# A change to a kernel

A Trainium2 kernel in raw Bass. Each change is traced through the code before it is run; then its result is given, and at the end why.

## The inputs

From the reference program:

~~~python
kernel_name = 'mk_gps_d2_gnn_r32_a1f4c3'
~~~

The reference program's inputs, by name, type and shape:

~~~text
x: float32 [3125, 256]
src: int32 [53125]
dst: int32 [53125]
L0_gnn_eps_down: float32 []
L0_gnn_W1_down: float32 [256, 64]
L0_gnn_lng_down: float32 [64]
L0_gnn_lnb_down: float32 [64]
L0_gnn_W2_down: float32 [64, 256]
L0_gnn_eps_up: float32 []
L0_gnn_W1_up: float32 [256, 64]
L0_gnn_lng_up: float32 [64]
L0_gnn_lnb_up: float32 [64]
L0_gnn_W2_up: float32 [64, 256]
L0_gnn_ln1_g: float32 [256]
L0_gnn_ln1_b: float32 [256]
L0_gnn_ln2_g: float32 [256]
L0_gnn_ln2_b: float32 [256]
L0_gnn_dir_emb: float32 [2, 256]
L0_mix_Wqkv: float32 [768, 256]
L0_mix_ln1_g: float32 [256]
L0_mix_ln1_b: float32 [256]
L0_mix_W1: float32 [256, 256]
L0_mix_b1: float32 [256]
L0_mix_W2: float32 [256, 256]
L0_mix_b2: float32 [256]
L0_mix_ln2_g: float32 [256]
L0_mix_ln2_b: float32 [256]
L0_ffn_gamma: float32 [256]
L0_ffn_beta: float32 [256]
L0_ffn_Wr: float32 [256, 8]
L0_ffn_br: float32 [8]
L0_ffn_W1: float32 [8, 256, 512]
L0_ffn_b1: float32 [8, 512]
L0_ffn_W2: float32 [8, 512, 256]
L0_ffn_b2: float32 [8, 256]
L1_gnn_W1: float32 [256, 256]
L1_gnn_b1: float32 [256]
L1_gnn_W2: float32 [256, 256]
L1_gnn_att_src: float32 [256]
L1_gnn_att_dst: float32 [256]
L1_gnn_b2: float32 [256]
L1_mix_Wq: float32 [256, 256]
L1_mix_Wkv: float32 [512, 256]
L1_mix_Wproj: float32 [256, 256]
L1_mix_bproj: float32 [256]
L1_ffn_gate_w: float32 [256, 16]
L1_ffn_gate_b: float32 [16]
L1_ffn_w1: float32 [16, 256, 512]
L1_ffn_w2: float32 [16, 256, 512]
L1_ffn_w3: float32 [16, 512, 256]
~~~

## The kernel

This version passes the check below. Parts that the changes do not touch are left out, as marked.

~~~python
from contextlib import ExitStack
import concourse.bass as bass
from concourse import mybir
F32 = mybir.dt.float32
BF16 = mybir.dt.bfloat16
F16 = mybir.dt.float16
I32 = mybir.dt.int32
ALU = mybir.AluOpType
ACT = mybir.ActivationFunctionType
AX = mybir.AxisListType
NODES = 3125
EDGES = 53125
C = 256
KC = C // 128
ROWS = 125
TILES = NODES // ROWS
GROUP = 5
GROUPS = TILES // GROUP
# ... lines 19 to 24 left out
WINS = NODES // WIN
# ... lines 26 to 33 left out
START = 1
# ... lines 35 to 37 left out
def rows_dma(eng, out, in_, sem):
    eng.dma_start(out[0:DMA_ROWS], in_[0:DMA_ROWS]).then_inc(sem, 16)
    eng.dma_start(out[DMA_ROWS:ROWS], in_[DMA_ROWS:ROWS]).then_inc(sem, 16)
# ... lines 41 to 46 left out
    def sb(self, name, shape, dt=F32):
        return self.stack.enter_context(self.nc.sbuf_tensor(f"{self.stage}_{name}", list(shape), dt))
# ... lines 49 to 80 left out
def transpose_group(nc, K, rows, banks):
    for k in range(KC):
        for u in range(GROUP):
            out = banks[k][:, u * ROWS:(u + 1) * ROWS] if u < 4 else banks[2][:, k * ROWS:(k + 1) * ROWS]
            last = nc.tensor.transpose(out, rows[:, u, k * 128:(k + 1) * 128], K.ident_f[0:ROWS, 0:ROWS])
    return last
# ... lines 87 to 90 left out
        last = nc.scalar.activation(dst[:, k, 4 * ROWS:GROWS], banks[2][:, k * ROWS:(k + 1) * ROWS], fn, **more)
# ... lines 92 to 101 left out
def two_by_two(eng, count, body):
    with eng.Fori(0, count // 2) as i:
        body(i * 2, 0, i)
        body(i * 2 + 1, 1, i)
    body(count - 1, 0, count // 2)
def overlapped(eng, count, early, late):
    for step in early:
        step(0, 0)
    with eng.Fori(0, count // 2) as i:
        late(i * 2, 0, lambda k: early[k](i * 2 + 1, 1))
        late(i * 2 + 1, 1, lambda k: early[k](i * 2 + 2, 0))
    late(count - 1, 0, lambda k: None)
# ... lines 114 to 132 left out
def front(nc, K, stage, D, w_y, y_width, w_kv, w_q, y_scale):
    with ExitStack() as st:
# ... lines 135 to 146 left out
        ps_t = [m.ps(f"ps_t{i}") for i in range(3)]
# ... lines 148 to 153 left out
        t_done, xt_ready, y_done, y_used, kv_done, kv_read, kv_exp, key_ready, key_used = (
            m.sem(n) for n in ("t_done", "xt_ready", "y_done", "y_used", "kv_done", "kv_read", "kv_exp",
# ... lines 156 to 168 left out
        def _(dve):
# ... lines 170 to 178 left out
            def normalise(g, b):
                dve.wait_ge(std_ready, g + 1 + START)
                nc.vector.reciprocal(rstd[:], std[:])
                dve.drain()
                dve.wait_ge(t_done, g + START)
                dve.wait_ge(xn_saved, g + START)
                for u in range(GROUP):
                    last = nc.vector.tensor_scalar(xn[:, u, :], K.X[:, g * GROUP + u, :], mv[:, u, 0:1],
                                                   rstd[:, u:u + 1], ALU.subtract, ALU.mult)
                last.then_inc(xn_ready, 1)
            def group(g, b, then):
                for u in range(GROUP):
                    t = g * GROUP + u
                    dve.wait_ge(y_done, t + 1 + START)
                    y = ps_y[u % 2][0:ROWS, 0:y_width]
                    if y_scale is None:
                        nc.vector.tensor_scalar(K.Y[:, t, 0:y_width], y, 0.0, None, ALU.add).then_inc(y_used, 1)
                    else:
                        nc.vector.tensor_scalar(K.Y[:, t, 0:y_width], y, y_scale[:, bass.ds(t, 1)], None,
                                                ALU.mult).then_inc(y_used, 1)
                    dve.wait_ge(kv_exp, t + 1 + START)
                    nc.vector.scalar_tensor_tensor(key[:, u % 2, :], e_kv[:, u % 2, :], 1.0, r_kv[:, u % 2, :],
                                                   ALU.min, ALU.add).then_inc(key_ready, 1)
                    if u < 2:
                        then(u)
                dve.drain()
                tiles = bass.ds(g * GROUP, GROUP)
                split3(dve, nc, K.Y[:, tiles, 0:y_width], y_rest[:],
                       [K.Yp[:, tiles, i * y_width:(i + 1) * y_width] for i in range(3)])
                dve.wait_ge(q_read, g + 2 + START)
                for h in range(KC):
                    last = nc.vector.scalar_tensor_tensor(K.QT[:, h, bass.ds(g * GROWS, GROWS)],
                                                          e_q[:, h, :], 1.0, r_q[:, h, :], ALU.min, ALU.add)
                last.then_inc(q_used, 1)
# ... lines 213 to 220 left out
        def _(pool):
            with pool.Fori(0, GROUPS) as g:
                pool.wait_ge(xn_ready, g + 1 + START)
                nc.gpsimd.tensor_copy(K.XN[:, bass.ds(g * GROUP, GROUP), :], xn[:]).then_inc(xn_saved, 1)
        @block.scalar
        def _(act):
# ... lines 227 to 229 left out
            def transposed(g, b):
                act.wait_ge(t_done, g + 1 + START)
                copy_transposed(nc, xt[b], ps_t).then_inc(xt_ready, 1)
            def group(g, b, then):
                for u in range(GROUP):
                    t = g * GROUP + u
                    act.wait_ge(kv_done, t + 1 + START)
                    act.wait_ge(key_ready, (t if u == 0 else t - 1) + START)
                    act.wait_ge(key_used, (t if u == 0 else t - 1) + START)
                    nc.scalar.activation(e_kv[:, u % 2, :], ps_kv[u % 2][0:ROWS, 0:C], ACT.Exp)
                    nc.scalar.activation(r_kv[:, u % 2, :], ps_kv[u % 2][0:ROWS, 0:C], ACT.Relu)
                    nc.scalar.activation(val[:, u % 2, :, 0:128],
                                         ps_kv[u % 2][0:ROWS, C:2 * C].rearrange("p (k f) -> p k f", k=KC),
                                         ACT.Copy).then_inc(kv_exp, 1)
                    if u == 1:
                        then(0)
                    if u == 3:
                        then(1)
                act.wait_ge(q_done, g + 1 + START)
                act.wait_ge(q_used, g + START)
                for dst, fn in ((e_q, ACT.Exp), (r_q, ACT.Relu)):
                    last = copy_transposed(nc, dst, ps_t, fn)
                last.then_inc(q_read, 1)
            overlapped(act, GROUPS, (root, transposed), group)
        @block.tensor
        def _(pe):
# ... lines 256 to 264 left out
            def transposes(g, b):
                pe.wait_ge(xn_ready, g + 1 + START)
                pe.wait_ge(q_read, g + START)
                transpose_group(nc, K, xn, ps_t).then_inc(t_done, 1)
            def transposed(g, b):
                pe.wait_ge(xt_ready, g + 1 + START)
            def group(g, b, then):
                for u in range(GROUP):
                    t = g * GROUP + u
                    cols = slice(u * ROWS, (u + 1) * ROWS)
                    pe.wait_ge(y_used, (t if u == 0 else t - 1) + START)
                    for k in range(KC):
                        last = nc.tensor.matmul(ps_y[u % 2][0:ROWS, 0:y_width], xt[b][:, k, cols], wy[:, k, :],
                                                start=(k == 0), stop=(k == KC - 1))
                    last.then_inc(y_done, 1)
                    pe.wait_ge(kv_exp, (t if u == 0 else t - 1) + START)
                    for k in range(KC):
                        last = nc.tensor.matmul(ps_kv[u % 2][0:ROWS, :], xt[b][:, k, cols], wkv[:, k, :],
                                                start=(k == 0), stop=(k == KC - 1))
                    last.then_inc(kv_done, 1)
                    if u:
                        key_value_sum(g, u - 1)
                    if u == 3:
                        then(0)
                then(1)
                for h in range(KC):
                    last = matmul_group(nc, ps_t, h, lambda k: wq[:, k, h * 128:(h + 1) * 128], xt[b])
                last.then_inc(q_done, 1)
                key_value_sum(g, GROUP - 1)
            overlapped(pe, GROUPS, (transposes, transposed), group)
            last = zero_bank(nc, K, acc, KC * 129, start=False)
            last.then_inc(sum_done, 1)
def mix_tail_l0(nc, K, D):
    with ExitStack() as st:
# ... lines 299 to 309 left out
        ps_t = [m.ps(f"ps_t{i}") for i in range(3)]
# ... lines 311 to 314 left out
        x1_ready, t_done, x1t_ready, h_done, ht_ready, o_done, o_used = (
            m.sem(n) for n in ("x1_ready", "t_done", "x1t_ready", "h_done", "ht_ready", "o_done", "o_used"))
# ... lines 317 to 326 left out
        def _(pool):
            with pool.Fori(0, GROUPS) as g:
                pool.wait_ge(a_done, g * GROUP + START)
                nc.gpsimd.tensor_copy(qt[:], K.QT[:, :, bass.ds(g * GROWS, GROWS)]).then_inc(qt_ready, 1)
        @block.vector
        def _(dve):
            def bc(n):
                return vec[:, n, :].unsqueeze(1).broadcast_to([ROWS, GROUP, C])
            def normalise(g, src, out, n):
                layer_norm_stats(dve, nc, lambda u: src[:, u, :], stats, mv, var_eps,
                                 GROUP).then_inc(var_ready[n], 1)
                dve.wait_ge(std_ready[n], g + 1 + START)
                nc.vector.reciprocal(rstd[:], std[:])
                dve.drain()
                for u in range(GROUP):
                    nc.vector.tensor_scalar(out[:, u, :], src[:, u, :], mv[:, u, 0:1], rstd[:, u:u + 1],
                                            ALU.subtract, ALU.mult)
                dve.drain()
                nc.vector.tensor_tensor(out[:], out[:], bc(2 * n), ALU.mult)
                dve.drain()
                return nc.vector.tensor_tensor(out[:], out[:], bc(2 * n + 1), ALU.add)
            def attention(g, b):
                for u in range(GROUP):
# ... lines 350 to 356 left out
                    for k in range(KC):
                        last = nc.vector.tensor_tensor(
                            att[:, u, k * 128:(k + 1) * 128].rearrange("p (a d) -> p a d", d=HD),
                            a[:, k, 0:128].rearrange("p (a d) -> p a d", d=HD),
                            den[:, u, k, :].unsqueeze(2).broadcast_to([ROWS, HPB, HD]), ALU.mult)
                    last.then_inc(a_used, 1)
                dve.drain()
                nc.vector.tensor_tensor(att[:], att[:], K.XN[:, bass.ds(g * GROUP, GROUP), :], ALU.add)
                dve.drain()
                normalise(g, att, x1[b], 0).then_inc(x1_ready, 1)
            def mlp(g, b, then):
                then(0)
# ... lines 369 to 375 left out
                normalise(g, att, x1[b], 1)
                dve.drain()
                nc.vector.tensor_tensor(K.X[:, bass.ds(g * GROUP, GROUP), :],
                                        K.X[:, bass.ds(g * GROUP, GROUP), :], x1[b][:], ALU.add)
            dve.wait_ge(w_in, 8 * 16 + START)
            overlapped(dve, GROUPS, (attention,), mlp)
        @block.scalar
        def _(act):
# ... lines 384 to 386 left out
            def mlp(g, b, then):
                act.wait_ge(t_done, g + 1 + START)
                copy_transposed(nc, x1t, ps_t).then_inc(x1t_ready, 1)
                then(0)
                act.wait_ge(h_done, g + 1 + START)
                copy_transposed(nc, ht, ps_t, ACT.Gelu, b1).then_inc(ht_ready, 1)
                root(g, 1)
            act.wait_ge(w_in, 8 * 16 + START)
            overlapped(act, GROUPS, (lambda g, b: root(g, 0),), mlp)
        @block.tensor
        def _(pe):
# ... lines 398 to 407 left out
            def mlp(g, b, then):
                pe.wait_ge(x1_ready, g + 1 + START)
                pe.wait_ge(ht_ready, g + START)
                transpose_group(nc, K, x1[b], ps_t).then_inc(t_done, 1)
                then(0)
                pe.wait_ge(x1t_ready, g + 1 + START)
                for h in range(KC):
                    last = matmul_group(nc, ps_t, h, lambda k: w1[:, k, h * 128:(h + 1) * 128], x1t)
# ... lines 416 to 425 left out
            overlapped(pe, GROUPS, (attention,), mlp)
def build_adjacency(nc, K, D):
    with ExitStack() as st:
# ... lines 429 to 449 left out
        row = m.sb("row", (1, 2, WINS))
# ... lines 451 to 460 left out
        ps_t = [m.ps(f"ps_t{i}", (128, 1024), BF16) for i in range(4)]
        e_in, made, span_ready, spread, table_ready = (
            m.sem(n) for n in ("e_in", "made", "span_ready", "spread", "table_ready"))
        keyed, one_ready, more_ready, more_used, win_done, win_read, t_done, t_read, stored, tile_used = (
            m.sem(n) for n in ("keyed", "one_ready", "more_ready", "more_used", "win_done", "win_read", "t_done", "t_read",
# ... lines 466 to 468 left out
        def _(sp):
# ... lines 470 to 472 left out
            def store(t, b, i):
# ... lines 474 to 476 left out
                rows_dma(sp, K.adj[bass.ds(t, 1)].rearrange("t p n -> (t p) n"),
                         adj[b][:].rearrange("p t d -> p (t d)"), stored)
                sp.wait_ge(t_read, t + 1 + START)
                rows_dma(sp, K.adj_t[bass.ds(t, 1)].rearrange("t p n -> (t p) n"), adj_t[b][:], stored)
            two_by_two(sp, TILES, store)
# ... lines 482 to 497 left out
        def _(dve):
# ... lines 499 to 504 left out
            v.tensor_scalar(off[:], src_f[:], 0.5, 1.0 / ROWS, ALU.add, ALU.mult)
# ... lines 506 to 510 left out
            v.scalar_tensor_tensor(off[:], hi[:], float(ROWS), src_f[:], ALU.mult, ALU.is_gt)
# ... lines 512 to 516 left out
            v.scalar_tensor_tensor(low, hi[:], -float(ROWS), src_f[:], ALU.mult, ALU.add)
            v.scalar_tensor_tensor(key, dst_f[:], float(TILES), hi[:], ALU.mult, ALU.add)
# ... lines 519 to 522 left out
            v.tensor_scalar(rank_down[:], chunk_no[:], -1.0, float(CHUNK_ROWS), ALU.mult, ALU.add)
# ... lines 524 to 528 left out
            v.tensor_tensor(here[:], here[:], here2[:], ALU.mult)
            dve.drain()
            for q in range(4):
                v.tensor_scalar(span[:, 0, q, :], here[:, q, :], rank_up[:, q:q + 1], None, ALU.mult)
                last = v.tensor_scalar(span[:, 1, q, :], here[:, q, :], rank_down[:, q:q + 1], None, ALU.mult)
# ... lines 534 to 537 left out
            v.tensor_scalar(row[:, 0, :], ends[:, 1, :], -1.0, float(CHUNK_ROWS), ALU.mult, ALU.add)
            dve.drain()
            v.tensor_scalar(row[:, 0, :], row[:, 0, :], float(CHUNKS), None, ALU.min)
            dve.drain()
            v.tensor_tensor(row[:, 1, :], ends[:, 0, :], row[:, 0, :], ALU.subtract)
            dve.drain()
            v.tensor_copy(table[:, 0:WINS], row[:, 0, :])
            v.tensor_reduce(most_chunks[:], row[:, 1, :], AX.X, ALU.max)
# ... lines 546 to 551 left out
            def tile(t, b, i):
                for w in range(WPT):
                    win, half = t * WPT + w, (b * WPT + w) % 2
                    first = dve.value_load(table[:, bass.ds(win, 1)], min_val=0, max_val=CHUNKS)
                    dve.wait_ge(win_done, win + 1 + START)
                    v.tensor_scalar(key_here[half][:], key_all[:, bass.ds(first, FIXED)],
                                    win_key[:, bass.ds(win, 1)], None, ALU.subtract).then_inc(keyed, 1)
                    v.tensor_tensor(one_s[half][:], K.number_row[:, None, 0:ROWS].to_broadcast((CH, FIXED, ROWS)),
                                    low_all[:, bass.ds(first, FIXED)][:, :, None].to_broadcast((CH, FIXED, ROWS)),
# ... lines 561 to 565 left out
                    with dve.Fori(0, more) as n:
                        dve.wait_ge(more_used, win * more + n + 1 + START)
                        v.tensor_scalar(more_s[:], K.number_row[:, 0:ROWS],
                                        low_all[:, bass.ds(first + n + FIXED, 1)], None, ALU.is_equal)
                        v.tensor_scalar(more_k[:], key_row[:], win_key[:, bass.ds(win, 1)],
                                        key_all[:, bass.ds(first + n + FIXED, 1)], ALU.add,
                                        ALU.is_equal).then_inc(more_ready, 1)
            two_by_two(dve, TILES, tile)
        @block.scalar
        def _(act):
            def tile(t, b, i):
# ... lines 577 to 587 left out
                act.wait_ge(t_done, t + 1 + START)
                for n in range(4):
                    z = min((n + 1) * 8, TILES) - n * 8
                    last = nc.scalar.activation(
                        adj_t[b][:, n * 8 * ROWS:(n * 8 + z) * ROWS].rearrange("p (u s) -> p u s", s=ROWS),
                        ps_t[n][0:ROWS, 0:z * 128].rearrange("p (u s) -> p u s", s=128)[:, :, 0:ROWS], ACT.Copy)
                last.then_inc(t_read, 1)
            two_by_two(act, TILES, tile)
        @block.tensor
        def _(pe):
# ... lines 598 to 606 left out
            def tile(t, b, i):
                for w in range(WPT):
# ... lines 609 to 615 left out
                    with pe.Fori(0, more) as n:
# ... lines 617 to 621 left out
                for s in range(TILES):
                    last = nc.tensor.transpose(ps_t[s // 8][0:ROWS, (s % 8) * 128:(s % 8) * 128 + ROWS],
                                               adj[b][:, s, :], K.ident_b[0:ROWS, 0:ROWS])
                last.then_inc(t_done, 1)
            two_by_two(pe, TILES, tile)
def load_tiles(sp, buffers, source, arrived, used):
    def load(t, c):
        rows_dma(sp, buffers[c], source[bass.ds(t, 1)].rearrange("t p n -> (t p) n"), arrived[c])
    for t in range(4):
        load(t, t)
    with sp.Fori(1, TILES // 4) as j:
# ... lines 633 to 639 left out
def four_by_four(eng, body):
    with eng.Fori(0, TILES // 4) as j:
# ... lines 642 to 644 left out
def gin_down(nc, K):
    with ExitStack() as st:
# ... lines 647 to 667 left out
        def _(dve):
            def tile(t, b, i):
# ... lines 670 to 672 left out
                nc.vector.tensor_copy(K.DEG[:, bass.ds(t, 1)], ps[b][0:ROWS, 192:193]).then_inc(used, 1)
            two_by_two(dve, TILES, tile)
# ... lines 675 to 720 left out
def gin_tail(nc, K, stage, D, way, base, out):
    first = way == "down"
    with ExitStack() as st:
# ... lines 724 to 728 left out
        wide = m.sb("wide", (ROWS, 2, C))
# ... lines 730 to 735 left out
        row = m.sb("row", (ROWS, GROUP, C))
        xt = m.sb("xt", (128, KC, GROWS))
        rest = m.sb("rest", (ROWS, GROUP, 64))
        ps_t = [m.ps(f"ps_t{i}") for i in range(3)]
# ... lines 740 to 745 left out
        row_ready, t_done, xt_ready, y_done, y_used = (
            m.sem(n) for n in ("row_ready", "t_done", "xt_ready", "y_done", "y_used"))
# ... lines 748 to 751 left out
        def _(pool):
            pool.wait_ge(w_in, loads * 16 + START)
            def tile(g, b, i):
                tiles = bass.ds(g * GROUP, GROUP)
                pool.wait_ge(o_used, (g if b == 0 else g - 1) * 3 + START)
                nc.gpsimd.tensor_tensor(base_d[b][:], base[:, tiles, :],
                                        direction[:].unsqueeze(1).broadcast_to([ROWS, GROUP, C]),
                                        ALU.add).then_inc(base_ready, 1)
                if first:
                    pool.wait_ge(row_ready, g + 1 + START)
                    nc.gpsimd.tensor_copy(out[:, tiles, :], row[:]).then_inc(row_saved, 1)
            two_by_two(pool, GROUPS, tile)
        @block.sync
        def _(sp):
# ... lines 766 to 771 left out
            sp.dma_start(wide[:, 0, :], D[g + f"ln{n}_g"].partition_broadcast(ROWS)).then_inc(w_in, 16)
            sp.dma_start(wide[:, 1, :], D[g + f"ln{n}_b"].partition_broadcast(ROWS)).then_inc(w_in, 16)
# ... lines 774 to 778 left out
        def _(dve):
            v = nc.vector
            def normalise(buf, scale, shift, width, n, g):
                layer_norm_stats(dve, nc, lambda u: buf[:, u, :], stats, mv, var_eps, GROUP).then_inc(var_ready[n], 1)
                dve.wait_ge(std_ready[n], g + 1 + START)
                v.reciprocal(rstd[:], std[:])
                dve.drain()
                for u in range(GROUP):
                    v.tensor_scalar(buf[:, u, :], buf[:, u, :], mv[:, u, 0:1], rstd[:, u:u + 1],
                                    ALU.subtract, ALU.mult)
                dve.drain()
                v.tensor_tensor(buf[:], buf[:], scale.unsqueeze(1).broadcast_to([ROWS, GROUP, width]), ALU.mult)
                dve.drain()
                return v.tensor_tensor(buf[:], buf[:], shift.unsqueeze(1).broadcast_to([ROWS, GROUP, width]), ALU.add)
# ... lines 793 to 797 left out
            def hidden(g, b):
                tiles = bass.ds(g * GROUP, GROUP)
                dve.wait_ge(h_done, g + START)
                v.scalar_tensor_tensor(hid[:], K.Y[:, tiles, 0:64], eps1[:], K.AGG[:, tiles, :], ALU.mult, ALU.add)
                dve.drain()
                normalise(hid, narrow[:, 0, :], narrow[:, 1, :], 64, 0, g)
                dve.drain()
                v.tensor_scalar(hid[:], hid[:], 0.0, None, ALU.max).then_inc(hid_ready, 1)
            def group(g, b, then):
                tiles = bass.ds(g * GROUP, GROUP)
                if first:
                    dve.wait_ge(t_done, g + START)
                    dve.wait_ge(row_saved, g + START)
                else:
                    then(0)
                    dve.drain()
                dve.wait_ge(base_ready, g + 1 + START)
                for k, (lo, hi) in enumerate(PAIRS):
                    dve.wait_ge(o_done, g * 3 + k + 1 + START)
                    v.tensor_tensor(row[:, lo:hi, :],
                                    ps_o[k % 2][0:ROWS, 0:(hi - lo) * C].rearrange("p (u c) -> p u c", c=C),
                                    base_d[b][:, lo:hi, :], ALU.add).then_inc(o_used, 1)
                dve.drain()
                v.tensor_scalar(row[:], row[:], 0.0, None, ALU.max)
                dve.drain()
                last = normalise(row, wide[:, 0, :], wide[:, 1, :], C, 1, g)
                if first:
                    last.then_inc(row_ready, 1)
                    dve.drain()
                    then(0)
                    dve.wait_ge(y_done, g + 1 + START)
                    v.tensor_scalar(K.Y[:, tiles, 0:64], ps_y[0:ROWS, 0:GROUP * 64].rearrange("p (u f) -> p u f", f=64),
                                    0.0, None, ALU.add).then_inc(y_used, 1)
                    dve.drain()
                    split3(dve, nc, K.Y[:, tiles, 0:64], rest[:],
                           [K.Yp[:, tiles, i * 64:(i + 1) * 64] for i in range(3)])
                else:
                    dve.drain()
                    v.tensor_tensor(K.X[:, tiles, :], K.X[:, tiles, :], row[:], ALU.add)
            overlapped(dve, GROUPS, (hidden,), group)
        @block.scalar
        def _(act):
# ... lines 840 to 845 left out
            def group(g, b, then):
                if not first:
                    then(0)
                act.wait_ge(var_ready[1], g + 1 + START)
                nc.scalar.activation(std[:], var_eps[:], ACT.Sqrt).then_inc(std_ready[1], 1)
                if first:
                    act.wait_ge(t_done, g + 1 + START)
                    copy_transposed(nc, xt, ps_t).then_inc(xt_ready, 1)
                    then(0)
            overlapped(act, GROUPS, (hidden,), group)
        @block.tensor
        def _(pe):
# ... lines 858 to 865 left out
            def group(g, b, then):
                pe.wait_ge(hid_moved, g + 1 + START)
                for k, (lo, hi) in enumerate(PAIRS):
                    pe.wait_ge(o_used, (g * 3 + 1 if k == 2 else g * 3) + START)
                    for u in range(lo, hi):
                        last = nc.tensor.matmul(ps_o[k % 2][0:ROWS, (u - lo) * C:(u - lo + 1) * C],
                                                hid_t[:, u * ROWS:(u + 1) * ROWS], w2[:], start=True, stop=True)
                    last.then_inc(o_done, 1)
                if not first:
                    then(0)
                else:
                    pe.wait_ge(row_ready, g + 1 + START)
                    pe.wait_ge(xt_ready, g + START)
                    transpose_group(nc, K, row, ps_t).then_inc(t_done, 1)
                    then(0)
                    pe.wait_ge(xt_ready, g + 1 + START)
                    pe.wait_ge(y_used, g + START)
                    for u in range(GROUP):
                        for k in range(KC):
                            last = nc.tensor.matmul(ps_y[0:ROWS, u * 64:(u + 1) * 64], xt[:, k, u * ROWS:(u + 1) * ROWS],
                                                    wy[:, k, :], start=(k == 0), stop=(k == KC - 1))
                    last.then_inc(y_done, 1)
            pe.wait_ge(w_in, loads * 16 + START)
            overlapped(pe, GROUPS, (hidden,), group)
# ... lines 890 to 896 left out
def route(nc, K, D, X):
    E, L0 = X.n, X.layer == 0
    names = ("L0_ffn_Wr", "L0_ffn_br") if L0 else ("L1_ffn_gate_w", "L1_ffn_gate_b")
    with ExitStack() as st:
        m = Memory(nc, st, f"route{X.layer}")
        wr = m.sb("wr", (128, KC, E))
        bias = m.sb("bias", (ROWS, E))
# ... lines 904 to 910 stand in the diff
        at_f = m.sb("at_f", (ROWS, GROUP, 8))
        gap, grown, denom = (m.sb(n, (ROWS, GROUP)) for n in ("gap", "grown", "denom"))
        pick = m.sb("pick", (ROWS, TILES, 2, E))
        both = m.sb("both", (ROWS, TILES, E))
        below = m.sb("below", (ROWS, ROWS))
        keep = m.sb("keep", (ROWS, E, TILES))
        total = m.sb("total", (ROWS, E, TILES))
# ... lines 918 to 933 left out
        ps_t = [m.ps(f"ps_t{i}") for i in range(3)]
        ps_l, ps_p, ps_s, ps_r = m.ps("ps_l"), m.ps("ps_p"), m.ps("ps_s"), m.ps("ps_r")
        w_in, var_ready, std_ready, row_ready, saved, t_done, xt_ready, l_done, l_used, gap_ready, grown_ready = (
            m.sem(n) for n in ("w_in", "var_ready", "std_ready", "row_ready", "saved", "t_done", "xt_ready",
# ... lines 938 to 940 left out
        block = m.block()
        loads = 4 if L0 else 2
        norms = 2 if L0 else 1
        @block.sync
        def _(sp):
            sp.dma_start(wr[:], D[names[0]].rearrange("(k p) o -> p k o", p=128)).then_inc(w_in, 16)
            sp.dma_start(bias[:], D[names[1]].partition_broadcast(ROWS)).then_inc(w_in, 16)
# ... lines 948 to 956 stand in the diff
        def _(pool):
            nc.gpsimd.memset(below[:], 1.0).then_inc(filled, 1)
            pool.wait_ge(filled, 1 + START)
            nc.gpsimd.affine_select(out=below[:], in_=below[:], compare_op=ALU.is_gt, fill=0.0,
                                    base=0, pattern=[[1, ROWS]], channel_multiplier=-1)
            nc.gpsimd.iota(tile_no[:], [[128, X.slot_tiles]], base=0, channel_multiplier=0,
                           allow_small_or_imprecise_dtypes=True)
# ... lines 964 to 968 left out
        def _(dve):
            v = nc.vector
            def normalise(src, out, g, n):
                layer_norm_stats(dve, nc, src, stats, mv, var_eps, GROUP).then_inc(var_ready, 1)
                dve.wait_ge(std_ready, g * norms + n + 1 + START)
                v.reciprocal(rstd[:], std[:])
                dve.drain()
                for u in range(GROUP):
                    last = v.tensor_scalar(out[:, u, :], src(u), mv[:, u, 0:1], rstd[:, u:u + 1],
                                           ALU.subtract, ALU.mult)
# ... lines 979 to 997 stand in the diff
                dve.drain()
                for u in range(GROUP):
                    v.max(top[:, u, :], logit[:, u, :])
                dve.drain()
                for u in range(GROUP):
                    v.max_index(top_at[:, u, :], top[:, u, :], logit[:, u, :])
# ... lines 1004 to 1007 left out
                for n in range(2):
                    v.tensor_tensor(pick[:, tiles, n, :],
                                    K.number_f[0:ROWS, 0:E].unsqueeze(1).broadcast_to([ROWS, GROUP, E]),
                                    at_f[:, :, n:n + 1].broadcast_to([ROWS, GROUP, E]), ALU.is_equal)
                dve.wait_ge(grown_ready, g + 1 + START)
                v.tensor_scalar(denom[:], grown[:], 1.0, None, ALU.add)
                dve.drain()
                v.reciprocal(denom[:], denom[:])
                dve.drain()
# ... lines 1017 to 1022 stand in the diff
            v.memset(keep[:, :, 0:1], 0.0)
            dve.wait_ge(counted, 1 + START)
            v.tensor_copy(total[:], ps_s[0:ROWS, 0:TILES * E].rearrange("p (t e) -> p e t", e=E))
            dve.drain()
            v.tensor_tensor_scan(run[:].rearrange("p e t -> p (e t)"), keep[:].rearrange("p e t -> p (e t)"),
                                 total[:].rearrange("p e t -> p (e t)"), 0.0, ALU.mult, ALU.add)
# ... lines 1029 to 1039 left out
            v.tensor_tensor_scan(base[:, 2, :], base[:, 1, :], base[:, 0, :], 0.0, ALU.mult, ALU.add)
# ... lines 1041 to 1044 left out
            v.tensor_tensor(passed[:], tile_no[0:1].unsqueeze(2).broadcast_to([1, X.slot_tiles, E]),
                            base[0:1, 2, :].unsqueeze(1).broadcast_to([1, X.slot_tiles, E]), ALU.is_ge)
            dve.drain()
            v.tensor_tensor(place[:], place[:], base[:, 3, :].unsqueeze(1).broadcast_to([ROWS, TILES, E]), ALU.add)
# ... lines 1049 to 1058 left out
            for n in range(2):
                v.tensor_tensor(picked[:, :, n, :], pick[:, :, n, :], place[:], ALU.mult)
# ... lines 1061 to 1070 left out
            with dve.Fori(0, GROUPS) as g:
                dve.wait_ge(hot_used, g + START)
                for u in range(GROUP):
                    for n in range(2):
                        at = bass.ds(g * (GROUP * 2) + u * 2 + n, 1)
                        v.tensor_scalar(low_hot[:, u * 2 + n, :], K.number_row[0:ROWS, :], part[:, 1, at], None,
                                        ALU.is_equal)
                        v.tensor_scalar(high_hot[:, u * 2 + n, 0, :], K.number_row[0:ROWS, 0:X.slot_tiles],
                                        part[:, 0, at], tile_at[:, bass.ds(g * GROUP + u, 1)],
                                        ALU.is_equal, ALU.mult)
                        v.tensor_scalar(high_hot[:, u * 2 + n, 1, :], K.number_row[0:ROWS, 0:X.slot_tiles],
                                        part[:, 0, at], place_at[:], ALU.is_equal, ALU.mult).then_inc(hot_ready, 1)
            dve.wait_ge(rows_found, 1 + START)
            v.tensor_scalar(row_at[:], ps_r[:, 0:X.slot_tiles], float(ROWS), None, ALU.mult)
            dve.drain()
            v.tensor_tensor(row_at[:], row_at[:], ps_r[:, X.slot_tiles:2 * X.slot_tiles], ALU.add)
            dve.drain()
# ... lines 1088 to 1108 stand in the diff
                    for k in range(KC):
# ... lines 1110 to 1115 stand in the diff
            nc.tensor.matmul(ps_s[0:ROWS, 0:TILES * E], K.ones[0:ROWS, 0:ROWS], flat, start=True, stop=True).then_inc(counted, 1)
            zero_bank(nc, K, ps_r, 2 * X.slot_tiles, start=True)
            with pe.Fori(0, GROUPS) as g:
                for n in range(GROUP * 2):
                    pe.wait_ge(hot_ready, g * (GROUP * 2) + n + 1 + START)
                    last = nc.tensor.matmul(ps_r[:, 0:2 * X.slot_tiles], low_hot[:, n, :],
                                            high_hot[:, n, :, :].rearrange("p a s -> p (a s)"), start=False, stop=False)
                last.then_inc(hot_used, 1)
            zero_bank(nc, K, ps_r, 2 * X.slot_tiles, start=False).then_inc(rows_found, 1)
def ahead(eng, count, early, late):
    early(0, 0, 0)
    with eng.Fori(0, count // 2) as i:
# ... lines 1128 to 1132 left out
def experts(nc, K, D, X):
    L0, H = X.layer == 0, X.hidden
    HB = H // 128
    with ExitStack() as st:
# ... lines 1137 to 1148 left out
        ps_t = m.ps("ps_t")
# ... lines 1150 to 1161 left out
        def _(sp):
            def tile(t, b, i):
                e = sp.value_load(K.owner[:, bass.ds(t, 1)], min_val=0, max_val=X.n - 1)
                one = bass.ds(e, 1)
                fresh = sp.value_load(K.fresh[:, bass.ds(t, 1)], min_val=0, max_val=1)
# ... lines 1167 to 1190 left out
            two_by_two(sp, X.slot_tiles, tile)
        @block.gpsimd
        def _(pool):
            def gather(t, b, i):
                pool.wait_ge(rows_used, t + START)
                nc.gpsimd.tensor_copy(idx[b][:], K.slot_row[:, bass.ds(t, 1)]).then_inc(idx_ready, 1)
                pool.wait_ge(idx_ready, t + 1 + START)
                carry(pool, m)
                nc.gpsimd.indirect_dma_start(
                    out=rows[b][:], out_offset=None, in_=K.rows_dram.rearrange("t p c -> (t p) c"),
                    in_offset=bass.IndirectOffsetOnAxis(ap=idx[b][:, 0:1], axis=0)).then_inc(rows_in[b], 16)
            two_by_two(pool, X.slot_tiles, gather)
        @block.tensor
        def _(pe):
# ... lines 1205 to 1207 left out
            def turn(t, b, i):
                pe.wait_ge(rows_in[b], (i + 1) * 16)
                pe.wait_ge(xt_ready, t + START)
                for k in range(KC):
                    last = nc.tensor.transpose(ps_t[:, k * 128:(k + 1) * 128], rows[b][:, k * 128:(k + 1) * 128],
# ... lines 1213 to 1236 left out
            with pe.Fori(0, (last - 2) // 2) as i:
# ... lines 1238 to 1250 left out
        def _(act):
            def move(t, b, i):
                act.wait_ge(rows_used, t + 2 + START)
                nc.scalar.activation(xt[b][:].rearrange("p k s -> p (k s)"), ps_t[:, 0:C], ACT.Copy).then_inc(xt_ready, 1)
# ... lines 1255 to 1266 left out
            def store(t, b, i):
                act.wait_ge(out_ready, t + 2 + START)
                act.dma_start(K.slot_out[bass.ds(t * 128, 128), :], out[b][:]).then_inc(stored[b], 16)
# ... lines 1270 to 1273 left out
            with act.Fori(0, (last - 2) // 2) as i:
# ... lines 1275 to 1289 left out
        def _(dve):
            dve.nop().then_inc(out_ready, 1)
            def product(t, b, i):
                if not L0:
                    dve.wait_ge(h_ready, t + 1 + START)
                    dve.wait_ge(o_done, t + START)
                    nc.vector.tensor_tensor(hid[b][:], gate[b][:], ps_g[b][:], ALU.mult).then_inc(hid_ready, 1)
# ... lines 1297 to 1305 left out
def combine(nc, K, X, result):
    with ExitStack() as st:
# ... lines 1308 to 1314 left out
        def _(pool):
            def group(g, b, i):
                pool.wait_ge(added, (g if b == 0 else g - 1) + START)
                nc.gpsimd.tensor_copy(slot_g[b][:], K.slot[:, bass.ds(g * (GROUP * 2), GROUP * 2)]).then_inc(copied, 1)
                pool.wait_ge(copied, g + 1 + START)
                carry(pool, m)
                for n in range(GROUP * 2):
                    nc.gpsimd.indirect_dma_start(
                        out=got[b][:, n, :], out_offset=None, in_=K.slot_out[0:X.slot_tiles * 128, :],
                        in_offset=bass.IndirectOffsetOnAxis(ap=slot_g[b][:, n:n + 1], axis=0)).then_inc(gathered[b], 16)
            two_by_two(pool, GROUPS, group)
        @block.vector
        def _(dve):
            def group(g, b, i):
                dve.wait_ge(gathered[b], (i + 1) * (GROUP * 2 * 16))
                for n in range(2):
                    for u in range(GROUP):
                        t = g * GROUP + u
                        last = nc.vector.scalar_tensor_tensor(K.X[:, t, :], got[b][:, 2 * u + n, :],
                                                              K.gate[:, t, n:n + 1], K.X[:, t, :],
                                                              ALU.mult, ALU.add)
                    if n == 0:
                        dve.drain()
                last.then_inc(added, 1)
            two_by_two(dve, GROUPS, group)
        @block.sync
        def _(sp):
            if result is not None:
                view = result.rearrange("(t p) c -> p t c", p=ROWS)
                with sp.Fori(0, GROUPS) as g:
                    sp.wait_ge(added, g + 1 + START)
                    tiles = bass.ds(g * GROUP, GROUP)
                    for a, z in ((0, DMA_ROWS), (DMA_ROWS, ROWS)):
                        sp.dma_start(view[a:z, tiles, :], K.X[a:z, tiles, :]).then_inc(stored, 16)
                sp.wait_ge(stored, GROUPS * 32 + START)
# ... lines 1350 to 1364 left out
def mix_tail_l1(nc, K, D):
    with ExitStack() as st:
# ... lines 1367 to 1373 left out
        ps_t = [m.ps(f"ps_t{i}") for i in range(3)]
        ps_a = [m.ps(f"ps_a{i}") for i in range(2)]
        ps_o = [m.ps(f"ps_o{i}") for i in range(2)]
        w_in, qt_ready, a_done, a_used, att_ready, t_done, att_t_ready, o_done, o_used = (
            m.sem(n) for n in ("w_in", "qt_ready", "a_done", "a_used", "att_ready", "t_done", "att_t_ready",
# ... lines 1379 to 1386 left out
        def _(pool):
            with pool.Fori(0, GROUPS) as g:
                pool.wait_ge(a_done, g * GROUP + START)
                nc.gpsimd.tensor_copy(qt[:], K.QT[:, :, bass.ds(g * GROWS, GROWS)]).then_inc(qt_ready, 1)
        @block.vector
        def _(dve):
            dve.wait_ge(w_in, 32 + START)
            with dve.Fori(0, GROUPS) as g:
                dve.wait_ge(t_done, g + START)
                for u in range(GROUP):
# ... lines 1397 to 1403 left out
                    for k in range(KC):
                        last = nc.vector.tensor_tensor(
                            att[:, u, k * 128:(k + 1) * 128].rearrange("p (a d) -> p a d", d=HD),
                            a[:, k, 0:128].rearrange("p (a d) -> p a d", d=HD),
                            den[:, u, k, :].unsqueeze(2).broadcast_to([ROWS, HPB, HD]), ALU.mult)
# ... lines 1409 to 1411 left out
                tiles = bass.ds(g * GROUP, GROUP)
                nc.vector.tensor_tensor(K.X[:, tiles, :], K.X[:, tiles, :],
                                        bias[:].unsqueeze(1).broadcast_to([ROWS, GROUP, C]), ALU.add)
# ... lines 1415 to 1421 left out
        def _(act):
            with act.Fori(0, GROUPS) as g:
                act.wait_ge(t_done, g + 1 + START)
                copy_transposed(nc, att_t, ps_t).then_inc(att_t_ready, 1)
        @block.tensor
        def _(pe):
            pe.wait_ge(w_in, 32 + START)
            with pe.Fori(0, GROUPS) as g:
# ... lines 1430 to 1440 left out
                transpose_group(nc, K, att, ps_t).then_inc(t_done, 1)
# ... lines 1442 to 1449 left out
def gcn(nc, K, D):
    with ExitStack() as st:
# ... lines 1452 to 1478 left out
        def _(dve):
            dve.wait_ge(b_in, 16 + START)
            def tile(t, b, i):
# ... lines 1482 to 1488 left out
                nc.vector.scalar_tensor_tensor(acc[:], acc[:], K.DINV[:, bass.ds(t, 1)], bias[:], ALU.mult, ALU.add)
# ... lines 1490 to 1492 left out
            two_by_two(dve, TILES, tile)
def gat_project(nc, K, D):
    with ExitStack() as st:
# ... lines 1496 to 1498 left out
        row = m.sb("row", (ROWS, GROUP, C))
# ... lines 1500 to 1504 left out
        ps_t = [m.ps(f"ps_t{i}") for i in range(3)]
        ps_y = [m.ps(f"ps_y{i}") for i in range(2)]
        w_in, row_ready, t_done, xt_ready, y_done, y_used, src_ready, turned, line_ready, line_out, spread = (
            m.sem(n) for n in ("w_in", "row_ready", "t_done", "xt_ready", "y_done", "y_used", "src_ready",
# ... lines 1509 to 1522 left out
        def _(pool):
            with pool.Fori(0, GROUPS) as g:
                pool.wait_ge(t_done, g + START)
                nc.gpsimd.tensor_copy(row[:], K.XN[:, bass.ds(g * GROUP, GROUP), :]).then_inc(row_ready, 1)
        @block.scalar
        def _(act):
            with act.Fori(0, GROUPS) as g:
                act.wait_ge(t_done, g + 1 + START)
                copy_transposed(nc, xt, ps_t).then_inc(xt_ready, 1)
        @block.vector
        def _(dve):
            dve.wait_ge(w_in, 48 + START)
            with dve.Fori(0, GROUPS) as g:
                for u in range(GROUP):
# ... lines 1537 to 1540 left out
                    for n in range(2):
                        nc.vector.tensor_tensor_reduce(out=prod[:, n, :], in0=y[:, u, :], in1=vec[:, n, :], scale=1.0,
                                                       scalar=0.0, op0=ALU.mult, op1=ALU.add,
                                                       accum_out=dots[:, n, u:u + 1])
                    dve.drain()
                tiles = bass.ds(g * GROUP, GROUP)
                nc.vector.tensor_copy(K.Y[:, tiles, :], y[:])
                nc.vector.tensor_copy(at_src[:, tiles], dots[:, 0, :])
                nc.vector.tensor_copy(K.AT_DST[:, tiles], dots[:, 1, :])
# ... lines 1550 to 1552 left out
            nc.vector.tensor_copy(line[:], ps_t[0][0:TILES, 0:ROWS]).then_inc(line_ready, 1)
        @block.tensor
        def _(pe):
            pe.wait_ge(w_in, 48 + START)
            with pe.Fori(0, GROUPS) as g:
                pe.wait_ge(row_ready, g + 1 + START)
                pe.wait_ge(xt_ready, g + START)
                transpose_group(nc, K, row, ps_t).then_inc(t_done, 1)
# ... lines 1561 to 1569 left out
            nc.tensor.transpose(ps_t[0][0:TILES, 0:ROWS], at_src[:], K.ident_f[0:ROWS, 0:ROWS]).then_inc(turned, 1)
def gat(nc, K, D):
    quads = [(a, min(a + 4, TILES)) for a in range(0, TILES, 4)]
    NQ = len(quads)
    with ExitStack() as st:
# ... lines 1575 to 1583 left out
        ps_t = [m.ps(f"ps_t{i}") for i in range(4)]
        ps_o = [m.ps(f"ps_o{i}") for i in range(2)]
        arrived = [m.sem(f"in{i}") for i in range(4)]
        b_in, cnt_used, scored, first_exp, exped, weighed, t_done, t_read, o_done, o_used = (
            m.sem(n) for n in ("b_in", "cnt_used", "scored", "first_exp", "exped", "weighed", "t_done",
# ... lines 1589 to 1598 left out
        def _(dve):
            v = nc.vector
            def scores(t, r, j):
                b, c = r % 2, r % 4
                dve.wait_ge(arrived[c], (j + r // 4 + 1) * 32 + START)
                own = cnt[c][:, bass.ds(t * ROWS, ROWS)]
                v.tensor_tensor(own, own, K.ident_b[0:ROWS, 0:ROWS], ALU.add)
                v.tensor_copy(cell(b, dst), K.AT_DST[:, bass.ds(t, 1)])
                dve.drain()
                v.tensor_scalar(absent[:], cnt[c][:], 0.0, -1e30, ALU.is_equal, ALU.mult)
# ... lines 1609 to 1614 left out
                v.scalar_tensor_tensor(cell(b, low), cell(b, top), 0.2, cell(b, top), ALU.mult, ALU.max)
                dve.drain()
                v.tensor_tensor(cell(b, shift1), cell(b, dst), cell(b, low), ALU.subtract)
                v.scalar_tensor_tensor(cell(b, shift5), cell(b, dst), 0.2, cell(b, low), ALU.mult,
                                       ALU.subtract).then_inc(scored, 1)
            def weigh(t, r):
# ... lines 1621 to 1624 left out
                v.tensor_tensor_reduce(out=prob[b][:], in0=score[b][:], in1=cnt[c][:], scale=1.0, scalar=0.0,
                                       op0=ALU.mult, op1=ALU.add, accum_out=cell(b, total)).then_inc(weighed, 1)
# ... lines 1627 to 1631 left out
            def finish(t, b):
                dve.wait_ge(o_done, t + 1 + START)
                v.scalar_tensor_tensor(acc[:], ps_o[b][0:ROWS, 0:C], cell(b, inv), bias[:], ALU.mult,
# ... lines 1635 to 1638 left out
            def step(j, r):
                t = j * 4 + r
                if not isinstance(t, int) or t + 1 < TILES:
                    scores(t + 1, r + 1, j)
                if not isinstance(t, int) or t >= 2:
# ... lines 1644 to 1649 left out
            with dve.Fori(0, TILES // 4 - 1) as j:
# ... lines 1651 to 1657 left out
        def _(act):
            def exponentials(t, b):
                act.wait_ge(scored, t + 1 + START)
                if not isinstance(t, int) or t >= 2:
                    act.wait_ge(t_done, (t - 1) * NQ + START)
# ... lines 1663 to 1666 left out
            def move(t):
                for n, (a, z) in enumerate(quads):
                    act.wait_ge(t_done, t * NQ + n + 1 + START)
                    nc.scalar.activation(prob_t[:, a * ROWS:z * ROWS], ps_t[n % 4][0:ROWS, 0:(z - a) * ROWS],
# ... lines 1671 to 1676 left out
            with act.Fori(1, TILES // 2) as i:
# ... lines 1678 to 1683 left out
        def _(pe):
            def tile(t, b, i):
                pe.wait_ge(weighed, t + 1 + START)
                for n, (a, z) in enumerate(quads):
                    pe.wait_ge(t_read, t * NQ + max(n - 3, 0) + START)
                    for s in range(a, z):
                        last = nc.tensor.transpose(ps_t[n % 4][0:ROWS, (s - a) * ROWS:(s - a + 1) * ROWS],
                                                   prob[b][:, s * ROWS:(s + 1) * ROWS], K.ident_f[0:ROWS, 0:ROWS])
                    last.then_inc(t_done, 1)
# ... lines 1693 to 1699 left out
            two_by_two(pe, TILES, tile)
class Kept:
    pass
def program(nc, D, result):
    X0, X1 = Experts(0), Experts(1)
    slots = 128 * max(X0.slot_tiles, X1.slot_tiles)
    K = Kept()
    K.adj = nc.dram_tensor("adjacency", (TILES, ROWS, TILES * ROWS), BF16).ap()
    K.adj_t = nc.dram_tensor("adjacency_t", (TILES, ROWS, NODES), BF16).ap()
    K.rows_dram = nc.dram_tensor("expert_rows", (TILES, ROWS, C), F32).ap()
    K.slot_out = nc.dram_tensor("slot_out", (slots, C), F32).ap()
    K.src_line = nc.dram_tensor("src_line", (TILES, ROWS), F32).ap()
    with ExitStack() as all_:
        def sb(stack, name, shape, dt=F32):
            return stack.enter_context(nc.sbuf_tensor(name, list(shape), dt))
        K.X = sb(all_, "X", (ROWS, TILES, C))
        K.ident_f, K.ident_b = sb(all_, "ident_f", (128, 128)), sb(all_, "ident_b", (128, 128), BF16)
        K.number_row, K.number_f = sb(all_, "number_row", (128, 128), F16), sb(all_, "number_f", (128, 128))
        K.zeros, K.ones = sb(all_, "zeros", (1, 512)), sb(all_, "ones", (128, 128))
        K.DEG, K.DINV, K.AT_DST = (sb(all_, n, (ROWS, TILES)) for n in ("DEG", "DINV", "AT_DST"))
        K.slot, K.gate = sb(all_, "slot", (ROWS, TILES * 2), I32), sb(all_, "gate", (ROWS, TILES, 2))
        K.slot_row = sb(all_, "slot_row", (128, slots // 128), I32)
        K.owner, K.fresh = sb(all_, "owner", (1, 128), I32), sb(all_, "fresh", (1, 128), I32)
        K.kv = sb(all_, "kv", (128, KC, KVW))
# ... lines 1724 to 1787 left out
~~~

## The check

Each version is built for the chip and then run in the instruction-level simulator with its race detector on. The run must end, and the outputs must be finite and agree with the reference within bounds. A version can fail by a data race, a semaphore race, a deadlock, NaN or inf, wrong values, a read of memory that it has not written, or a refusal by the build. The simulator fills memory that was never written with NaN and refuses most reads of bytes that still belong to an earlier tile. The race detector takes semaphore waits and drains, with what follows from them, as order. Queue order serves between TensorE's matmuls and transposes, except in the row-tile case below; on another engine it does not order a compute instruction's write after an earlier compute instruction's read, whatever the distance. It also counts as data races, when nothing orders them, two engines on one PSUM bank and 32-partition quadrant, reads included; two matmuls from different row tiles of one tiling mode into one bank and quadrant; and two Pool instructions in which different Q7 cores both read or both write the same 16 partitions, the cores being counted from each operand's start partition. A wait on an engine's compute instruction covers its earlier compute instructions. Most reads of SBUF or PSUM bytes last written under another tensor's name are refused, padding included.

## Change 1, to the kernel above

~~~diff
--- before.py
+++ after.py
@@ -904,7 +904,7 @@
         wide = m.sb("wide", (ROWS, 2, C))
         stats, mv = m.sb("stats", (ROWS, GROUP, 6)), m.sb("mv", (ROWS, GROUP, 2))
         var_eps, std, rstd = (m.sb(n, (ROWS, GROUP)) for n in ("var_eps", "std", "rstd"))
-        row = m.sb("row", (ROWS, GROUP, C))
+        row = [m.sb(f"row{i}", (ROWS, GROUP, C)) for i in range(2)]
         xt = m.sb("xt", (128, KC, GROWS))
         logit = m.sb("logit", (ROWS, GROUP, E))
         top, top_at = m.sb("top", (ROWS, GROUP, 8)), m.sb("top_at", (ROWS, GROUP, 8), mybir.dt.uint32)
@@ -948,9 +948,10 @@
             if L0:
                 sp.dma_start(wide[:, 0, :], D["L0_ffn_gamma"].partition_broadcast(ROWS)).then_inc(w_in, 16)
                 sp.dma_start(wide[:, 1, :], D["L0_ffn_beta"].partition_broadcast(ROWS)).then_inc(w_in, 16)
-            with sp.Fori(0, GROUPS) as g:
+            def save(g, b, i):
                 sp.wait_ge(row_ready, g + 1 + START)
-                rows_dma(sp, K.rows_dram[bass.ds(g * GROUP, GROUP)].rearrange("t p c -> p t c"), row, saved)
+                rows_dma(sp, K.rows_dram[bass.ds(g * GROUP, GROUP)].rearrange("t p c -> p t c"), row[b], saved)
+            two_by_two(sp, GROUPS, save)
             sp.wait_ge(saved, GROUPS * 32 + START)
             sp.wait_ge(w_in, loads * 16 + START)
         @block.gpsimd
@@ -979,19 +980,23 @@
                 return last
             dve.wait_ge(w_in, loads * 16 + START)
             dve.wait_ge(made, 1 + START)
-            with dve.Fori(0, GROUPS) as g:
-                tiles = bass.ds(g * GROUP, GROUP)
-                dve.wait_ge(t_done, g + START)
-                dve.wait_ge(saved, g * 32 + START)
-                last = normalise(lambda u: K.X[:, g * GROUP + u, :], row, g, 0)
+            def prepare(g, b):
+                r = row[b]
+                if not isinstance(g, int):
+                    dve.wait_ge(t_done, (g - 1) + START)
+                    dve.wait_ge(saved, (g - 1) * 32 + START)
+                last = normalise(lambda u: K.X[:, g * GROUP + u, :], r, g, 0)
                 if L0:
                     dve.drain()
-                    normalise(lambda u: row[:, u, :], row, g, 1)
+                    normalise(lambda u: r[:, u, :], r, g, 1)
                     dve.drain()
-                    v.tensor_tensor(row[:], row[:], wide[:, 0, :].unsqueeze(1).broadcast_to([ROWS, GROUP, C]), ALU.mult)
+                    v.tensor_tensor(r[:], r[:], wide[:, 0, :].unsqueeze(1).broadcast_to([ROWS, GROUP, C]), ALU.mult)
                     dve.drain()
-                    last = v.tensor_tensor(row[:], row[:], wide[:, 1, :].unsqueeze(1).broadcast_to([ROWS, GROUP, C]), ALU.add)
+                    last = v.tensor_tensor(r[:], r[:], wide[:, 1, :].unsqueeze(1).broadcast_to([ROWS, GROUP, C]), ALU.add)
                 last.then_inc(row_ready, 1)
+            def choose(g, b, then):
+                tiles = bass.ds(g * GROUP, GROUP)
+                then(0)
                 dve.wait_ge(l_done, g + 1 + START)
                 v.tensor_tensor(logit[:], ps_l[0:ROWS, 0:GROUP * E].rearrange("p (u e) -> p u e", e=E),
                                 bias[:].unsqueeze(1).broadcast_to([ROWS, GROUP, E]), ALU.add).then_inc(l_used, 1)
@@ -1017,6 +1022,7 @@
                 v.tensor_copy(K.gate[:, tiles, 0], denom[:])
                 v.tensor_tensor(K.gate[:, tiles, 1], grown[:], denom[:], ALU.mult)
                 dve.drain()
+            overlapped(dve, GROUPS, (prepare,), choose)
             v.tensor_tensor(both[:], pick[:, :, 0, :], pick[:, :, 1, :], ALU.add).then_inc(picks_ready, 1)
             v.memset(keep[:], 1.0)
             dve.drain()
@@ -1088,21 +1094,24 @@
             v.tensor_copy(K.slot_row[:, 0:X.slot_tiles], row_at[:])
         @block.scalar
         def _(act):
-            with act.Fori(0, GROUPS) as g:
+            def roots(g, b):
                 for n in range(norms):
                     act.wait_ge(var_ready, g * norms + n + 1 + START)
                     nc.scalar.activation(std[:], var_eps[:], ACT.Sqrt).then_inc(std_ready, 1)
+            def group(g, b, then):
                 act.wait_ge(t_done, g + 1 + START)
                 copy_transposed(nc, xt, ps_t).then_inc(xt_ready, 1)
+                then(0)
                 act.wait_ge(gap_ready, g + 1 + START)
                 nc.scalar.activation(grown[:], gap[:], ACT.Exp).then_inc(grown_ready, 1)
+            overlapped(act, GROUPS, (roots,), group)
         @block.tensor
         def _(pe):
             pe.wait_ge(w_in, loads * 16 + START)
-            with pe.Fori(0, GROUPS) as g:
+            def group(g, b, i):
                 pe.wait_ge(row_ready, g + 1 + START)
                 pe.wait_ge(xt_ready, g + START)
-                transpose_group(nc, K, row, ps_t).then_inc(t_done, 1)
+                transpose_group(nc, K, row[b], ps_t).then_inc(t_done, 1)
                 pe.wait_ge(xt_ready, g + 1 + START)
                 pe.wait_ge(l_used, g + START)
                 for u in range(GROUP):
@@ -1110,6 +1119,7 @@
                         last = nc.tensor.matmul(ps_l[0:ROWS, u * E:(u + 1) * E], xt[:, k, u * ROWS:(u + 1) * ROWS],
                                                 wr[:, k, :], start=(k == 0), stop=(k == KC - 1))
                 last.then_inc(l_done, 1)
+            two_by_two(pe, GROUPS, group)
             pe.wait_ge(picks_ready, 1 + START)
             flat = both[:].rearrange("p t e -> p (t e)")
             nc.tensor.matmul(ps_p[0:ROWS, 0:TILES * E], below[:], flat, start=True, stop=True)
~~~

### Trace

1. The hunks, in order.
 - Buffers: `row` becomes two tensors `row0`, `row1` of (ROWS, GROUP, C) fp32, 5·256·4 = 5120 bytes per partition each.
 - SP: the save loop becomes `save(g, b, i)` under `two_by_two`, reading `row[b]` and incrementing the single semaphore `saved`.
 - DVE: the loop splits into `prepare(g, b)` (stats, `row[b]`, `row_ready`) and `choose(g, b, then)` (`ps_l`, logits, picks). Its waits on `t_done` and `saved` become `g - 1` forms and are skipped when g is a Python int.
 - DVE: `overlapped(dve, GROUPS, (prepare,), choose)` now drives both.
 - ACT: `roots` and `group` under `overlapped`; these touch `std`, `xt`, `ps_t`, `grown`.
 - PE: `group(g, b, i)` under `two_by_two`, transposing from `row[b]`.

2. Trip counts. TILES = 25 and GROUPS = 5. `two_by_two` gives (0,0), (1,1), (2,0), (3,1), then (4,0,2). `overlapped` gives early(0,0), late 0 with early(1,1), late 1 with early(2,0), late 2 with early(3,1), late 3 with early(4,0), late 4 with nothing. Each g from 0 to 4 is prepared once, and b = g % 2 everywhere, so producer and readers agree on the buffer.

3. Skipped waits. Only `prepare(0, 0)` receives an int, where `row0` has no reader yet. `prepare(1, 1)` has a loop expression for g, so it waits for `t_done` ≥ 1 and `saved` ≥ 1, the START values. `row1` is fresh, so that is enough.

4. Do the engines wait in a cycle? DVE runs prepare(0), using ACT's roots(0), and raises `row_ready` to 2. PE transposes group 0 and `t_done` becomes 2. ACT copies `xt`, then enters roots(1). DVE in choose(0) first runs prepare(1), whose `std_ready` comes from roots(1). PE meanwhile finishes the group 0 matmuls and raises `l_done`. DVE then reads `ps_l` and produces the gap, and ACT passes `gap_ready`. A middle trip, g = 2, has the same shape: roots(3) follows only `t_done` ≥ 4, which PE reaches from `row_ready` ≥ 4, already raised by prepare(2). At g = 4 there is no further prepare or root. No cycle appears.

5. Are the PE reads of `row[b]` closed before the rewrite? prepare(2) waits for `t_done` ≥ (2 - 1) + 1 = 2, meaning transpose group 0 is complete. prepare(4) waits for 4, meaning groups 0 to 2 are complete. The line `dve.wait_ge(t_done, (g - 1) + START)` covers this.

6. Are the DMA reads of `row[b]` closed by `saved`? `rows_dma` issues two DMAs, each with `.then_inc(sem, 16)`, so one group adds 32. prepare(2) is about to write `row0`, which save(0) reads, and waits for `saved` ≥ 1·32 + 1 = 33. From START = 1, that is 32 increments, which is right only if all of them come from save(0).
 What keeps save(1) from contributing? SP runs save(1) after `sp.wait_ge(row_ready, g + 1 + START)`, here 3. prepare(1) raised `row_ready` to 3 before DVE reached prepare(2). SP has no wait on `saved` between save(0) and save(1); its only such wait is after the loop. Four DMAs can therefore be in flight on one semaphore: two from `row0` and two from `row1`.

7. Could queue order rescue it? Both saves are issued from SP. The Trainium skill's page on DMA bandwidth and descriptors says completion is not FIFO per issuing engine, that participating SDMA engines finish independently, and that two in-flight DMAs sharing a semaphore can let the earlier threshold pass before the earlier transfer is done. Its advice is one semaphore per in-flight slot. Here `saved` might reach 33 with 24 increments from save(0) and 8 from save(1). DVE would then overwrite `row0` while save(0) still reads it.

8. Is there another path that orders save(0) before prepare(2)? `t_done` covers only PE transposes. Waits on `std_ready`, `l_done` and `grown_ready` lead to ACT and PE, neither of which waits on `saved`. The old loop had `dve.wait_ge(saved, g * 32 + START)` before writing group g, so save(g) could not be issued until every earlier save had landed; only one group was ever in flight. That implied separation is gone. The same exposure returns at prepare(3), value 65, with save(2) able to fill for save(1), and at prepare(4), value 97, with save(3) filling for save(2). Only the final `GROUPS * 32 + START` = 161 is a total and is unambiguous.

9. Remaining DVE scratch. In L1, prepare(0)'s last `tensor_scalar` instructions read `mv` and `rstd`, and prepare(1) follows at once. `rstd` is rewritten after `dve.wait_ge(std_ready...)`. That wait follows ACT's roots(1), which waits on `var_ready` from a DVE compute instruction issued after those reads, and a wait on an engine's compute instruction covers its earlier compute instructions. Whether `mv` is protected depends on the body of `layer_norm_stats`, which is left out; nothing is concluded. In L0 the drains before the `wide` operations close these reads.

10. ACT scratch. `std` is rewritten in roots(g+1) after a `var_ready` that DVE raises later than its reciprocal of the previous `std`. `grown` for g+1 is written after the next `gap_ready`, later in DVE order than choose(g)'s reads, and choose ends in `dve.drain()`. `xt` is rewritten after `t_done` for g+1, which PE raises after the earlier matmuls in its program order. All three hold.

11. PSUM and operands. `ps_t` is guarded by `pe.wait_ge(xt_ready, g + START)` and `ps_l` by `pe.wait_ge(l_used, g + START)`, both unchanged. Shapes and dtypes of `row[b]` equal the old `row`. The space total cannot be formed from the printed lines; growth is 5120 bytes.

12. Weighing. Deadlock, wrong buffer parity and PSUM conflicts are closed. The standing fault is `dve.wait_ge(saved, (g - 1) * 32 + START)`, first at g = 2, where increments of save(0) and save(1) can each meet the threshold with no order between them. The overwrite of `row0` during its DMA read is the consequence, but the ambiguous wait comes first. The forecast is a semaphore race on `saved`.

Verdict before the run: it fails with a semaphore race (chance of passing: 6 in 100).

### Result

The version failed with a semaphore race.

~~~text
SemaphoreRace: DVE (I-12200) waits for semaphore $105 route0_saved >= 33, which can be met by SP (I-5416) (incremented it to 17), SP (I-5421) (incremented it to 33) and also by SP (I-5433) (incremented it to 49), SP (I-5438) (incremented it to 65): on hardware the wait may pass after either.
~~~

## Trying a fix

Step 6 found it: the message's wait for 33 is prepare(2) on route0_saved; 17 and 33 are save(0)'s SP increments, 49 and 65 are save(1)'s. A repair can order save(1)'s increments after save(0)'s; SP can wait for that before issuing, without a new semaphore.

~~~diff
--- before.py
+++ after.py
@@ -951,4 +951,5 @@
             def save(g, b, i):
                 sp.wait_ge(row_ready, g + 1 + START)
+                sp.wait_ge(saved, g * 32 + START)
                 rows_dma(sp, K.rows_dram[bass.ds(g * GROUP, GROUP)].rearrange("t p c -> p t c"), row[b], saved)
             two_by_two(sp, GROUPS, save)
~~~

SP issues save(g) only after all g * 32 earlier increments, so 49 and 65 come after 17 and 33; the same holds at 65 and 97. No cycle arises, since the new wait depends only on issued DMAs. Both buffers and the early prepare stay. Left over are the unprinted body of `layer_norm_stats`, whose write of `mv` follows reads without a printed drain in L1, and layer 1's run; both are likely sound. Chance of passing: 88 in 100.

The patched version passed the check.

The pass confirms that the new SP wait removes the race on `saved`, with no deadlock; the patched version was not run on a chip. It cures the fault and keeps both buffers and the early `prepare`. It gives up any overlap between two saves. One semaphore per buffer, with DVE waiting for `(g - b) * 16 + START` on its own, would be another repair and keep that overlap, with the last SP wait split over both semaphores. That version was not run.

## Why change 1 failed

The deciding rule comes from the message and from the Trainium skill's DMA page: two DMAs in flight on one semaphore can let the earlier threshold pass early. An increment that a wait does not count is safe if ordered after the wait or after the counted increments. Before the change, `dve.wait_ge(saved, g * 32 + START)` stood ahead of `row_ready` for group g, so each save was issued only after all earlier ones had landed. After it, save(1) follows only prepare(1), which waits for the start value of `saved`, so save(1)'s increments are ordered after neither the wait for 33 nor save(0)'s increments. A chip could overwrite `row[0]` while save(0) still reads it; this was not tried on a chip.

The trace in hindsight. The verdict before the run was right. Steps 6 to 8 decided it, and their numbers hold on a recount, the split of 24 and 8 included. Step 9 left `mv` open because the body of `layer_norm_stats` is left out; the patched version keeps that code unchanged, and the check did not object to it. Step 4's absence of deadlock and step 2's parity are borne out in the simulator by the patched version, which adds one SP wait. The later exposures at 65 and 97 are not shown by the message, which stops at the first.

To carry over. When a buffer fed to DMAs is doubled while its completion semaphore stays single, check whether the next buffer's DMAs can be issued before the earlier threshold is reached; if so, that intermediate wait does not identify whose data has finished.
